# Token-routed gated expert MLP followed by a top-two feed-forward sum

A Trainium2 kernel in Tile, and a series of changes to it. Each change is traced through the code, then its result is given.

The kernel sorts 2048 tokens by expert into 17 passes of 128 rows, 13 with a single expert and 4 made of four 32-row units. For each pass GpSimd gathers the rows by indirect DMA, SP loads the expert matrices into seven `mp` slots, TensorE transposes and multiplies, ScalarE applies Silu, VectorE takes the statistics of the layer norms, and the rows are scattered to `out`. The normalised result is transposed into `hT2`, and the generators `ffn(0)` and `ffn(1)`, advanced by `step()` between and after the passes, run the feed-forward over 1024 tokens each, with a seven-product block scheme in the first layer and gated sums into eight rows in `acc` and `accT`. Semaphores are derived from the recorded accesses of each tile, and a slot of a tag is reused only after every access of the tile that held it.

## The reference

~~~python
import numpy as np
import jax
import jax.numpy as jnp
def _softmax(x, axis=-1):
    return jax.nn.softmax(x, axis=axis)
def _gelu(x):
    return jax.nn.gelu(x, approximate=True)
def _silu(x):
    return jax.nn.silu(x)
def _sigmoid(x):
    return jax.nn.sigmoid(x)
def _layernorm(x, axis=-1, eps=1e-05):
    m = jnp.mean(x, axis=axis, keepdims=True)
    v = jnp.var(x, axis=axis, keepdims=True)
    return (x - m) / jnp.sqrt(v + eps)
def _scatter_add(tgt, idx, src, axis=0):
    return tgt.at[idx].add(src)
def _segment_sum(src, seg, n):
    return jax.ops.segment_sum(src, seg, n)
kernel_name = 'mk_flamingo_gated_d1_seqx_r4_244abd'
def setup_inputs(seed: int=0):
    np.random.seed(seed)
    _w = jnp.asarray
    def _rec_inputs():
        import jax
        import jax.numpy as jnp
        _rk = jax.random.key(seed)
        x = -0.000125 + 0.9999 * jax.random.normal(jax.random.fold_in(_rk, 1), (4, 512, 512), jnp.float32)
        _lenS = 512 - jax.random.randint(jax.random.fold_in(_rk, 7), (4,), 0, max(1, 512 // 4) + 1, jnp.int32)
        _lenS2 = 512 - jax.random.randint(jax.random.fold_in(_rk, 8), (4,), 0, max(1, 512 // 4) + 1, jnp.int32)
        itok_BxS_13_99985 = jax.random.randint(jax.random.fold_in(_rk, 11), (4, 512), 13, 99986, jnp.int32)
        _ctx_2048P = jax.random.normal(jax.random.fold_in(_rk, 12), (4, 16, 512), jnp.float32)
        _ctx_2048c = jax.random.dirichlet(jax.random.fold_in(_rk, 512), 0.3 * jnp.ones((16,), jnp.float32), (4, 512))
        _ctx_2048t = jnp.einsum('bsk,bkd->bsd', _ctx_2048c, _ctx_2048P)
        _ctx_2048t = _ctx_2048t * jax.lax.rsqrt(jnp.mean(jnp.square(_ctx_2048t)) + 1e-12) * 0.953939
        ctx_2048 = 6.82029e-06 + 0.0200006 * (_ctx_2048t + 0.3 * jax.random.normal(jax.random.fold_in(_rk, 612), (4, 512, 512), jnp.float32))
        _g = jax.random.normal(jax.random.fold_in(_rk, 9001), (2, 1), jnp.float32)
        _g = jnp.sign(_g) * jnp.maximum(jnp.abs(_g), 1.0) + (_g == 0) * 1.0
        g_xattn = _g[0]
        g_ffn = _g[1]
        return (x, itok_BxS_13_99985, ctx_2048, g_xattn, g_ffn)
    x, itok_BxS_13_99985, ctx_2048, g_xattn, g_ffn = _rec_inputs()
    def _L0_xattn_setup():
        import jax, jax.numpy as jnp
        import numpy as np
        B, S, D = (4, 1024, 512)
        E = 4
        F = 2048 // E
        VOCAB = 25000
        key = jax.random.key(seed)
        k1, k2, k3, k4, k5 = jax.random.split(key, 5)
        hidden_states = jax.random.normal(k1, (B, S, D), dtype=jnp.float32)
        token_ids = jax.random.randint(k2, (B, S), 0, VOCAB, dtype=jnp.int64)
        Wg = jax.random.normal(k3, (E, F, D), dtype=jnp.float32) * 0.02
        Wu = jax.random.normal(k4, (E, F, D), dtype=jnp.float32) * 0.02
        Wd = jax.random.normal(k5, (E, D, F), dtype=jnp.float32) * 0.02
        return {'hidden_states': hidden_states, 'token_ids': token_ids, 'Wg': Wg, 'Wu': Wu, 'Wd': Wd}
    _L0_xattn_all = _L0_xattn_setup()
    _L0_xattn_in = {k: v for k, v in _L0_xattn_all.items() if k in ()}
    del _L0_xattn_all
    def _L0_ffn_setup():
        import jax, jax.numpy as jnp
        import numpy as np
        TOP_K = 2
        key = jax.random.key(seed)
        ks = jax.random.split(key, 5)
        B, S, D, INTER, E = (4, 512, 512, 512, 8)
        x = jax.random.normal(ks[0], (B, S, D), dtype=jnp.float32)
        w1 = jax.random.normal(ks[1], (INTER, D), dtype=jnp.float32) * (1.0 / np.sqrt(D))
        w3 = jax.random.normal(ks[2], (INTER, INTER), dtype=jnp.float32) * (1.0 / np.sqrt(INTER))
        w2 = jax.random.normal(ks[3], (D, INTER), dtype=jnp.float32) * (1.0 / np.sqrt(INTER))
        wr = jax.random.normal(ks[4], (E, D), dtype=jnp.float32) * (1.0 / np.sqrt(D))
        return {'x': x, 'w1': w1, 'w3': w3, 'w2': w2, 'wr': wr}
    _L0_ffn_all = _L0_ffn_setup()
    _L0_ffn_in = {k: v for k, v in _L0_ffn_all.items() if k in ('w1', 'w3', 'w2', 'wr')}
    del _L0_ffn_all
    return {'x': x, 'itok_BxS_13_99985': itok_BxS_13_99985, 'ctx_2048': ctx_2048, 'g_xattn': g_xattn, 'g_ffn': g_ffn, 'L0_ffn_w1': _L0_ffn_in['w1'], 'L0_ffn_w3': _L0_ffn_in['w3'], 'L0_ffn_w2': _L0_ffn_in['w2'], 'L0_ffn_wr': _L0_ffn_in['wr']}
def reference(x, itok_BxS_13_99985, ctx_2048, g_xattn, g_ffn, L0_ffn_w1, L0_ffn_w3, L0_ffn_w2, L0_ffn_wr):
    import jax
    import jax.numpy as jnp
    def _L0_xattn_ref(hidden_states, token_ids, Wg, Wu, Wd):
        import jax, jax.numpy as jnp
        import numpy as np
        B, S, D = (4, 1024, 512)
        E = 4
        F = 2048 // E
        VOCAB = 25000
        tokens_per_expert = VOCAB // E
        tid = jnp.clip(token_ids, 0, VOCAB - 1)
        expert_ids = jnp.minimum(tid // tokens_per_expert, E - 1)
        out = jnp.zeros_like(hidden_states)
        for e in range(E):
            g = jax.nn.silu(jnp.einsum('bsd,fd->bsf', hidden_states, Wg[e]))
            u = jnp.einsum('bsd,fd->bsf', hidden_states, Wu[e])
            y = jnp.einsum('bsf,df->bsd', g * u, Wd[e])
            out = jnp.where((expert_ids == e)[..., None], y, out)
        return out
    def _L0_ffn_ref(x, w1, w3, w2, wr):
        import jax, jax.numpy as jnp
        import numpy as np
        TOP_K = 2
        B, S, D = x.shape
        xr = x.reshape(-1, D)
        route_probs = jax.nn.softmax(xr @ wr.T, axis=-1)
        routes_k, indices_k = jax.lax.top_k(route_probs, TOP_K)
        gates = routes_k / jnp.sum(routes_k, axis=-1, keepdims=True)
        h = jax.nn.silu(xr @ w1.T)
        h = jax.nn.silu(h @ w3.T)
        h = h @ w2.T
        out = jnp.zeros_like(xr)
        for k in range(TOP_K):
            out = out.at[indices_k[:, k]].add(gates[:, k:k + 1] * h)
        return out.reshape(B, S, D)
    x = x + jnp.tanh(g_xattn[0]) * _L0_xattn_ref(_layernorm(x, axis=-1), itok_BxS_13_99985, ctx_2048, ctx_2048, ctx_2048)
    x = x + jnp.tanh(g_ffn[0]) * _L0_ffn_ref(_layernorm(x, axis=-1), L0_ffn_w1, L0_ffn_w3, L0_ffn_w2, L0_ffn_wr)
    return x
~~~

## The kernel

This version passes the check below.

~~~python
from contextlib import ExitStack
import concourse.bass as bass
import concourse.tile as tile
from concourse import mybir
from concourse.masks import make_identity
from concourse._compat import with_exitstack
F32 = mybir.dt.float32
BF16 = mybir.dt.bfloat16
F16 = mybir.dt.float16
I32 = mybir.dt.int32
I16 = mybir.dt.int16
AF = mybir.ActivationFunctionType
ALU = mybir.AluOpType
AX = mybir.AxisListType
SP = mybir.EngineType.SP
ACT = mybir.EngineType.Activation
P = 128
EPS = 1e-5
BOUNDS = (6250.0, 12500.0, 18750.0)
@with_exitstack
def tile_gated_moe_ffn(
    ctx: ExitStack,
    tc: tile.TileContext,
    x: bass.AP,
    ids: bass.AP,
    ctxT: bass.AP,
    g_xattn: bass.AP,
    g_ffn: bass.AP,
    w1T: bass.AP,
    w3T: bass.AP,
    w2T: bass.AP,
    wrT: bass.AP,
    out: bass.AP,
):
    nc = tc.nc
    NT, D = x.shape
    E = ctxT.shape[0] // D
    NR = 8
    Q = wrT.shape[1]
    KC = D // P
    NJ = NT // P
    NP = NJ + 1
    NF = NJ - (E - 1)
    G = P // Q
    assert E == 4 and G == 4
    TB = 1024
    NB = NT // TB
    HB = TB // 2
    TT = HB // P
    assert NB == 2 and KC == 4
    const = ctx.enter_context(tc.tile_pool(name="const", bufs=1))
    MP = 7
    mp = ctx.enter_context(tc.tile_pool(name="mp", bufs=MP))
    xp = ctx.enter_context(tc.tile_pool(name="xp", bufs=6))
    work = ctx.enter_context(tc.tile_pool(name="work", bufs=3))
    small = ctx.enter_context(tc.tile_pool(name="small", bufs=4))
    ps_mm = ctx.enter_context(tc.tile_pool(name="ps_mm", bufs=2, space=bass.MemoryType.PSUM))
    ps_x = ctx.enter_context(tc.tile_pool(name="ps_x", bufs=2, space=bass.MemoryType.PSUM))
    ps_y = ctx.enter_context(tc.tile_pool(name="ps_y", bufs=1, space=bass.MemoryType.PSUM))
    ps_tp = ctx.enter_context(tc.tile_pool(name="ps_tp", bufs=2, space=bass.MemoryType.PSUM))
    ps_acc = ctx.enter_context(tc.tile_pool(name="ps_acc", bufs=1, space=bass.MemoryType.PSUM))
    positions = ExitStack()
    pos = positions.enter_context(tc.tile_pool(name="pos", bufs=1))
    on_the_way = {
        "lane", "atlane12", "atlane4", "passes", "what", "place", "over", "rank_in", "incl",
        "keep", "cum", "hot", "before", "later", "stepped", "behind", "ones", "place0", "number",
        "idt", "pad", "psum", "padded", "lanes", "inpass",
    }
    def ct_(shape, dtype, name):
        if name in on_the_way:
            return pos.tile(list(shape), dtype, tag=name, name=name)
        return const.tile(list(shape), dtype, tag=name, name=name)
    idt = ct_([P, NJ], I32, "idt")
    nc.sync.dma_start(idt, ids)
    gates = ct_([P, 2], F32, "gates")
    def load_w(src, name):
        w = ffp.tile([P, KC, src.shape[1]], F32, tag=name, name=name)
        nc.sync.dma_start(w, src.rearrange("(k p) f -> p k f", p=P))
        return w
    cum = ct_([P, E + 1, NJ], BF16, "cum")
    nc.vector.memset(cum[:, 0, :], 1.0)
    nc.vector.memset(cum[:, E, :], 0.0)
    ones = ct_([P, P], BF16, "ones")
    nc.vector.memset(ones, 1.0)
    keep = ct_([P, E, NJ], F32, "keep")
    nc.vector.memset(keep, 1.0)
    nc.vector.memset(keep[:, :, 0:1], 0.0)
    ones_f = ct_([P, 2 * E], F32, "ones_f")
    nc.vector.memset(ones_f, 1.0)
    extra = ct_([P, 2, E], F32, "extra")
    nc.vector.memset(extra[:, 0, :], 0.0)
    nc.vector.memset(extra[:, 1, :], float(Q - 1))
    whole = ct_([P, 2, E], I32, "whole")
    nc.vector.memset(whole[:, 0, :], -P)
    nc.vector.memset(whole[:, 1, :], -Q)
    cut = ct_([P, 2 * E + 1], F32, "cut")
    nc.vector.memset(cut, 0.0)
    bounds = ct_([P, E - 1], F32, "bounds")
    for e in range(1, E):
        nc.vector.memset(bounds[:, e - 1 : e], BOUNDS[e - 1])
    steps = ct_([P, 2 * E - 1], F32, "steps")
    nc.vector.memset(steps, float(D))
    nc.vector.memset(steps[:, E - 1 : E], float(-(E - 1) * D))
    before = ct_([P, P], BF16, "before")
    nc.gpsimd.memset(before, -1.0)
    nc.gpsimd.affine_select(
        out=before, in_=before, pattern=[[-1, P]], compare_op=ALU.is_ge,
        fill=0.0, base=0, channel_multiplier=1,
    )
    H = 12
    lane = ct_([P, P, H], I16, "lane")
    nc.gpsimd.iota(lane, pattern=[[1, P], [0, H]], base=0, channel_multiplier=0)
    passes = ct_([P, NP, NJ], I16, "passes")
    nc.gpsimd.iota(passes, pattern=[[P, NP], [0, NJ]], base=0, channel_multiplier=0)
    number = ct_([P, NJ], F16, "number")
    nc.gpsimd.iota(
        number, pattern=[[1, NJ]], base=1, channel_multiplier=NJ,
        allow_small_or_imprecise_dtypes=True,
    )
    NU = NF + (NP - NF) * G
    place0 = ct_([P, NU], F32, "place0")
    nc.gpsimd.iota(
        place0[:, 0:NF], pattern=[[P, NF]], base=0, channel_multiplier=0,
        allow_small_or_imprecise_dtypes=True,
    )
    nc.gpsimd.iota(
        place0[:, NF:NU], pattern=[[Q, NU - NF]], base=NF * P, channel_multiplier=0,
        allow_small_or_imprecise_dtypes=True,
    )
    ident = ct_([P, P], F32, "ident")
    make_identity(nc, ident)
    rank = ct_([P, TT, NR], F32, "rank")
    for e in range(NR):
        nc.gpsimd.memset(rank[:, :, e : e + 1], float(NR - e))
    tg = ct_([P, 2], F32, "tg")
    nc.scalar.activation(tg, ones_f[:, 0:2], AF.Silu)
    nc.vector.tensor_tensor(
        cum[:, 1:E, :],
        idt.unsqueeze(1).to_broadcast([P, E - 1, NJ]),
        bounds.unsqueeze(2).to_broadcast([P, E - 1, NJ]),
        ALU.is_ge,
    )
    hot = ct_([P, E, NJ], BF16, "hot")
    nc.vector.tensor_sub(hot, cum[:, 0:E, :], cum[:, 1 : E + 1, :])
    cnt = ps_mm.tile([P, 2, E, NJ], F32, tag="mm", name="cnt")
    nc.tensor.matmul(cnt[:, 0], ones, hot, start=True, stop=True)
    nc.tensor.matmul(cnt[:, 1], before, hot, start=True, stop=True)
    idle = ps_mm.tile([P, D], F32, tag="mm", name="idle")
    def busy(n):
        for _ in range(n):
            nc.tensor.matmul(idle, ones, ones.unsqueeze(1).to_broadcast([P, D // P, P]), start=True, stop=True)
    busy(10)
    incl = ct_([P, E, NJ], F32, "incl")
    nc.vector.tensor_tensor_scan(
        incl.rearrange("p e j -> p (e j)"),
        keep.rearrange("p e j -> p (e j)"),
        cnt[:, 0].rearrange("p e j -> p (e j)"),
        0.0, ALU.mult, ALU.add,
    )
    num = ct_([P, 2, E], I32, "num")
    nc.vector.tensor_tensor(
        num, incl[:, :, NJ - 1].unsqueeze(1).to_broadcast([P, 2, E]), extra, ALU.add
    )
    size = ct_([P, 3, E], I32, "size")
    nc.vector.tensor_tensor(size[:, 0:3:2, :], num, whole, ALU.bitwise_and)
    nc.vector.tensor_sub(size[:, 1, :], size[:, 2, :], size[:, 0, :])
    def wide(a):
        return a.unsqueeze(2).to_broadcast([P, E, NJ])
    rank_in = ct_([P, E, NJ], F32, "rank_in")
    nc.vector.tensor_add(rank_in, incl, cnt[:, 1])
    nc.vector.tensor_tensor_scan(
        cut[:, 1 : 2 * E + 1], ones_f, size[:, 0:2, :].rearrange("p h e -> p (h e)"),
        0.0, ALU.mult, ALU.add,
    )
    over = ct_([P, E, NJ], F32, "over")
    nc.vector.tensor_tensor(over, rank_in, wide(size[:, 0, :]), ALU.is_ge)
    jump = ct_([P, E], F32, "jump")
    nc.vector.tensor_sub(jump, cut[:, E : 2 * E], cut[:, 1 : E + 1])
    place = ct_([P, E, NJ], F32, "place")
    nc.vector.tensor_tensor(place, rank_in, wide(cut[:, 0:E]), ALU.add)
    nc.vector.tensor_tensor(over, over, wide(jump), ALU.mult)
    start = ct_([P, 2 * E - 1], F32, "start")
    nc.vector.scalar_tensor_tensor(start, cut[:, 1 : 2 * E], 0.0, steps, ALU.is_le, ALU.mult)
    nc.vector.tensor_add(place, place, over)
    which0 = ct_([P, 1], I32, "which0")
    with nc.allow_low_precision("whole numbers below 4096"):
        nc.vector.tensor_reduce(which0, start, AX.X, ALU.add)
    nc.vector.tensor_mul(place, place, hot)
    padded = ct_([P, NJ], I16, "padded")
    with nc.allow_low_precision("whole numbers below 4096"):
        nc.vector.tensor_reduce(padded, place.rearrange("p e j -> p j e"), AX.X, ALU.add)
    lanes = ct_([P, NJ], I16, "lanes")
    nc.vector.tensor_single_scalar(lanes, padded, P - 1, op=ALU.bitwise_and)
    inpass = ct_([P, NJ], I16, "inpass")
    nc.vector.tensor_single_scalar(inpass, padded, -P, op=ALU.bitwise_and)
    atlane = [ct_([P, P, n], F16, f"atlane{n}") for n in (H, NJ - H)]
    def at_lane(h):
        j, n = (0, H) if h == 0 else (H, NJ - H)
        return nc.vector.tensor_tensor(
            atlane[h],
            lane[:, :, 0:n],
            lanes[:, j : j + n].unsqueeze(1).to_broadcast([P, P, n]),
            ALU.is_equal,
        )
    at_lane(0)
    what = ct_([P, NP, NJ], F16, "what")
    nc.vector.tensor_tensor(
        what, passes, inpass.unsqueeze(1).to_broadcast([P, NP, NJ]), ALU.is_equal
    )
    nc.vector.tensor_tensor(
        what, what, number.unsqueeze(1).to_broadcast([P, NP, NJ]), ALU.mult
    )
    at_lane(1)
    tok = ps_x.tile([P, NP], F32, tag="x", name="tok")
    for j in range(NJ):
        nc.tensor.matmul(
            tok, atlane[j // H][:, :, j % H], what[:, :, j], start=(j == 0), stop=(j == NJ - 1)
        )
    which = ct_([P, NU], I32, "which")
    later = ct_([P, 2 * E, NU], F32, "later")
    stepped = ct_([P, 2 * E - 1, NU], F32, "stepped")
    busy(21)
    from_row = ct_([P, NP], I32, "from_row")
    nc.vector.tensor_scalar(from_row, tok, -1.0, 0.0, ALU.add, ALU.max)
    nc.vector.tensor_tensor(
        later,
        place0.unsqueeze(1).to_broadcast([P, 2 * E, NU]),
        cut[:, 1 : 2 * E + 1].unsqueeze(2).to_broadcast([P, 2 * E, NU]),
        ALU.is_ge,
    )
    nc.vector.tensor_tensor(
        stepped,
        later[:, 0 : 2 * E - 1],
        steps.unsqueeze(2).to_broadcast([P, 2 * E - 1, NU]),
        ALU.mult,
    )
    with nc.allow_low_precision("whole numbers below 4096"):
        nc.vector.tensor_reduce(which, stepped.rearrange("p e n -> p n e"), AX.X, ALU.add)
    first = ct_([P, NU - NF], I32, "first")
    to_row = ct_([P, NP], I32, "to_row")
    def row_tables():
        pad = ct_([P, NP], F32, "pad")
        nc.vector.tensor_scalar(pad, tok, 1.0, float(4 * NT), ALU.is_lt, ALU.mult)
        nc.vector.scalar_tensor_tensor(to_row, tok, -1.0, pad, ALU.add, ALU.add)
        pads = ct_([P, E], F32, "pads")
        nc.vector.tensor_sub(pads, size[:, 2, :], num[:, 0, :])
        behind = ct_([P, E, NU - NF], F32, "behind")
        nc.vector.tensor_tensor(
            behind,
            later[:, E : 2 * E, NF:NU],
            pads.unsqueeze(2).to_broadcast([P, E, NU - NF]),
            ALU.mult,
        )
        psum = ct_([P, NU - NF], F32, "psum")
        nc.vector.tensor_reduce(psum, behind.rearrange("p e n -> p n e"), AX.X, ALU.add)
        nc.vector.tensor_sub(psum, place0[:, NF:NU], psum)
        nc.vector.tensor_scalar(
            first, psum, float(-NS * P), float(HB), ALU.add, ALU.min
        )
    NS = NF // 4 * 4
    assert NS == (NB * 2 - 1) * TT and E * (Q - 1) <= NF * P - NS * P
    hT2 = [ct_([P, G, KC, P], F32, f"hT2_{b}") for b in range(NB * 2 - 1)]
    hT2.append(ct_([P, KC, HB + Q], F32, "hT2_last"))
    def inputs(b):
        if b < NB * 2 - 1:
            return hT2[b].rearrange("p g k c -> p k g c")
        return hT2[b][:, :, 0:HB].rearrange("p k (g c) -> p k g c", g=TT)
    s1 = ct_([P, KC, TB], F32, "s1")
    acc = ps_acc.tile([P, D], F32, tag="acc", name="acc")
    accT = ps_acc.tile([P, KC, NR], F32, tag="acc", name="accT")
    aT = ct_([P, KC, Q], F32, "aT")
    nc.gpsimd.memset(aT, 0.0)
    x_first = ct_([P, P], F32, "x_first")
    nc.gpsimd.memset(x_first, 0.0)
    def moments(xt, name, mv=None):
        st = small.tile([P, 6], F32, tag="st", name=f"st_{name}")
        nc.vector.bn_stats(st, xt)
        if mv is None:
            mv = small.tile([P, 2], F32, tag="mv", name=f"mv_{name}")
        nc.vector.bn_aggr(mv, st)
        return mv
    def inverse_roots(var, name):
        n = var.shape[1]
        v, r, q, w, rs = (
            small.tile([P, n], F32, tag=f"{t}{n}", name=f"{t}_{name}") for t in ("v", "r", "q", "w", "rs")
        )
        def square():
            if n == 1:
                nc.vector.scalar_tensor_tensor(q, r, v, r, ALU.mult, ALU.mult)
            else:
                nc.vector.tensor_mul(q, r, r)
                nc.vector.tensor_mul(q, q, v)
        nc.vector.tensor_scalar_add(v, var, EPS)
        nc.vector.tensor_scalar(
            r.bitcast(I32), v.bitcast(I32), -0.5, float(0x5F3759DF), ALU.mult, ALU.add
        )
        square()
        nc.vector.tensor_scalar(w, q, 0.375, -1.25, ALU.mult, ALU.add)
        nc.vector.tensor_mul(w, w, q)
        nc.vector.scalar_tensor_tensor(r, w, 1.875, r, ALU.add, ALU.mult)
        square()
        nc.vector.tensor_scalar(q, q, -0.5, 1.5, ALU.mult, ALU.add)
        nc.vector.tensor_mul(rs, r, q)
        return rs
    def transposed(h, name):
        tp = ps_tp.tile([P, KC * P], F32, tag="tp", name=f"tp_{name}")
        for k in range(KC):
            nc.tensor.transpose(tp[:, k * P : (k + 1) * P], h[:, k * P : (k + 1) * P], ident)
        return tp
    order = [0, 1, 2, 3, 4, 5, 6, 7, 8, NF, 9, 10, NF + 1, 11, NF + 2, 12, NF + 3]
    assert sorted(order) == list(range(NP))
    xs, x1s, mvs, rss, hs, hTs, gTs, gs, hs2, mats = {}, {}, {}, {}, {}, {}, {}, {}, {}, {}
    pairs, scaled = {}, {}
    def gather(p):
        xt = xp.tile([P, D], F32, tag="x", name=f"x_{p}")
        nc.gpsimd.indirect_dma_start(
            out=xt,
            out_offset=None,
            in_=x,
            in_offset=bass.IndirectOffsetOnAxis(ap=from_row[:, p : p + 1], axis=0),
        )
        xs[p] = xt
    def pair(p):
        if p not in pairs:
            pairs[p] = small.tile([P, 2, 2], F32, tag="mvs", name=f"mvs_{p}")
        return pairs[p]
    def centre(p):
        i = order.index(p)
        mvs[p] = moments(xs[p], f"a{p}", pair(order[i - 3])[:, 1] if i >= 3 else None)
        hs[p] = work.tile([P, D], F32, tag="h", bufs=3, name=f"h_a{p}")
        nc.vector.tensor_scalar(hs[p], xs[p], mvs[p][:, 0:1], None, ALU.subtract)
    def scale(p):
        rss[p] = inverse_roots(mvs.pop(p)[:, 1:2], f"a{p}")
    def turn_in(p):
        tp = transposed(hs.pop(p), f"a{p}")
        hTs[p] = work.tile([P, KC * P], F32, tag="hT", bufs=2, name=f"hT_{p}")
        nc.scalar.copy(hTs[p], tp)
    def first_in(p):
        st = small.tile([P, 6], F32, tag="st", name=f"st_a{p}")
        nc.vector.bn_stats(st, xs[p])
        mvs[p] = small.tile([P, 2], F32, tag="mv", name=f"mv_a{p}")
        nc.vector.bn_aggr(mvs[p], st)
        hTs[p] = work.tile([P, KC * P], F32, tag="hT", bufs=2, name=f"hT_{p}")
        n = D // 2
        for i in range(2):
            h = work.tile([P, n], F32, tag="h", bufs=3, name=f"h_a{p}_{i}")
            nc.vector.tensor_scalar(
                h, xs[p][:, i * n : (i + 1) * n], mvs[p][:, 0:1], None, ALU.subtract
            )
            tp = ps_tp.tile([P, n], F32, tag="tp", name=f"tp_a{p}_{i}")
            for k in range(n // P):
                nc.tensor.transpose(tp[:, k * P : (k + 1) * P], h[:, k * P : (k + 1) * P], ident)
            nc.scalar.copy(hTs[p][:, i * n : (i + 1) * n], tp)
    units = [
        (p, i)
        for p in order
        for i in (range(p, p + 1) if p < NF else range(NF + (p - NF) * G, NF + (p - NF + 1) * G))
    ]
    loaded = []
    def load(n):
        for p, i in units[len(loaded) : len(loaded) + n]:
            at = nc.values_load(
                look_up(i),
                engines=[SP],
                min_val=0,
                max_val=(E - 1) * D,
                skip_runtime_bounds_check_because="an expert's number, times D",
            )
            m = mp.tile([P, KC, D], F32, tag="m", name=f"m_{i}")
            nc.sync.dma_start(m, ctxT[bass.ds(at, D), :].rearrange("(k p) f -> p k f", p=P))
            mats.setdefault(p, []).append(m)
            loaded.append(p)
    def load_free(i):
        n = len(loaded)
        while n < len(units) and (n < MP or order.index(units[n - MP][0]) < i):
            n += 1
        load(n - len(loaded))
    def expert_product(out_ps, lhs, p, inside=None):
        n = P // len(mats[p])
        for k in range(KC):
            if k == KC - 1 and inside is not None:
                inside()
            for i, m in enumerate(mats[p]):
                nc.tensor.matmul(
                    out_ps[i * n : (i + 1) * n, :],
                    lhs[:, k * P + i * n : k * P + (i + 1) * n],
                    m[:, k, :],
                    start=(k == 0),
                    stop=(k == KC - 1),
                )
    def up(p, inside=None):
        z = ps_mm.tile([P, D], F32, tag="mm", name=f"z_{p}")
        expert_product(z, hTs.pop(p), p, inside)
        g = work.tile([P, D], F32, tag="g", bufs=2, name=f"g_{p}")
        rs = rss.pop(p)
        nc.scalar.activation(g, z, AF.Silu, scale=rs)
        nc.vector.scalar_tensor_tensor(g, z, rs, g, ALU.mult, ALU.mult)
        gs[p] = g
    def turn_mid(p):
        tp = transposed(gs.pop(p), f"g{p}")
        gT = work.tile([P, KC * P], F32, tag="gT", bufs=2, name=f"gT_{p}")
        nc.scalar.copy(gT, tp)
        gTs[p] = gT
    def down(p):
        y = ps_mm.tile([P, D], F32, tag="mm", name=f"y_{p}")
        expert_product(y, gTs.pop(p), p)
        mats.pop(p)
        xt = xs.pop(p)
        nc.vector.scalar_tensor_tensor(xt, y, tg[:, 0:1], xt, ALU.mult, ALU.add)
        nc.gpsimd.indirect_dma_start(
            out=out,
            out_offset=bass.IndirectOffsetOnAxis(ap=to_row[:, p : p + 1], axis=0),
            in_=xt,
            in_offset=None,
            bounds_check=NT - 1,
            oob_is_err=False,
        )
        x1s[p] = xt
    def norms(p_in, p_out):
        if p_out is None:
            return
        xt = x1s[p_out]
        mv = pair(p_out)
        moments(xt, f"f{p_out}", mv[:, 0])
        n = 1 if p_in is None else 2
        rs = inverse_roots(mv[:, 0:n, 1], f"f{p_out}")
        if p_in is not None:
            rss[p_in] = rs[:, 1:2]
        if p_out < NS:
            shift = small.tile([P, 1], F32, tag="shift", name=f"shift_{p_out}")
            nc.vector.scalar_tensor_tensor(
                shift, mv[:, 0, 0:1], -1.0, rs[:, 0:1], ALU.mult, ALU.mult
            )
            scaled[p_out] = rs[:, 0:1], shift
            return
        h = work.tile([P, D], F32, tag="h", bufs=3, name=f"h_f{p_out}")
        nc.vector.tensor_scalar(h, x1s.pop(p_out), mv[:, 0, 0:1], rs[:, 0:1], ALU.subtract, ALU.mult)
        hs2[p_out] = h
    def norm_out(p):
        rs, shift = scaled.pop(p)
        h = work.tile([P, D], F32, tag="h", bufs=3, name=f"h_f{p}")
        nc.scalar.activation(h, x1s.pop(p), AF.Identity, bias=shift, scale=rs)
        hs2[p] = h
    turned_sets = {}
    def turned_set(b):
        if b not in turned_sets:
            if b < 2:
                part = s1.rearrange("p k t -> p (k t)")[:, b * KC * HB : (b + 1) * KC * HB]
                turned_sets[b] = part.rearrange("p (q c) -> p q c", q=4)
            else:
                turned_sets[b] = ffp.tile([P, 4, KC * P], F32, tag="w2", name="turned_2")
        return turned_sets[b]
    def turn_set(p):
        b, i = divmod(p, 4)
        nc.vector.transpose(
            turned_set(b).rearrange("p q (k i t) -> p k q i t", i=4, t=Q)[:, :, :, i, :],
            hs2.pop(p).rearrange("p (k q t) -> p k q t", k=KC, q=4),
        )
    def exchange(b):
        for q in range(4):
            for g in range(G):
                nc.sync.dma_start(
                    hT2[b][q * Q : (q + 1) * Q, g].rearrange("p k c -> p (k c)"),
                    turned_set(b)[g * Q : (g + 1) * Q, q, :],
                )
    def turn_out(p):
        tp = transposed(hs2.pop(p), f"f{p}").rearrange("p (k t) -> p k t", k=KC)
        if p < NF:
            nc.scalar.copy(hT2[-1][:, :, (p - NS) * P : (p - NS + 1) * P], tp)
            return
        for i in range(G):
            n = (p - NF) * G + i
            place = (NF - NS) * P + n * Q
            at = nc.values_load(
                first[0:1, n : n + 1],
                engines=[ACT],
                min_val=min(place - E * (Q - 1), HB),
                max_val=min(place, HB),
                skip_runtime_bounds_check_because="its place less at most E (Q - 1) pads, at most HB",
            )
            nc.scalar.copy(hT2[-1][:, :, bass.ds(at, Q)], tp[:, :, i * Q : (i + 1) * Q])
    def route(b, lt):
        def st(name, shape=(P, TT, NR)):
            return small.tile(list(shape), F32, tag=name, name=f"{name}_{b}")
        def wide(a):
            return a.unsqueeze(2).to_broadcast([P, TT, NR])
        def first_max(src, i):
            mx = st(f"mx{i}", (P, TT))
            nc.vector.tensor_reduce(mx, src, AX.X, ALU.max)
            oh = st(f"oh{i}")
            nc.vector.tensor_tensor(oh, src, wide(mx), ALU.is_equal)
            nc.vector.tensor_mul(oh, oh, rank)
            rk = st(f"rk{i}", (P, TT))
            nc.vector.tensor_reduce(rk, oh, AX.X, ALU.max)
            nc.vector.tensor_tensor(oh, oh, wide(rk), ALU.is_equal)
            return mx, oh
        l1 = lt[:, :, 0:NR]
        m1, oh1 = first_max(l1, 1)
        l2 = st("l2")
        nc.vector.scalar_tensor_tensor(l2, oh1, -1e30, l1, ALU.mult, ALU.add)
        m2, oh2 = first_max(l2, 2)
        d = st("d", (P, TT))
        nc.vector.tensor_sub(d, m1, m2)
        half = st("half", (P, TT))
        nc.scalar.activation(half, d, AF.Tanh, scale=0.5)
        p1 = st("p1", (P, TT))
        nc.vector.tensor_scalar(p1, half, 0.5, 0.5, ALU.mult, ALU.add)
        p2 = st("p2", (P, TT))
        nc.vector.tensor_scalar(p2, half, -0.5, 0.5, ALU.mult, ALU.add)
        g = small.tile([P, TT, Q], F32, tag="g", bufs=2, name=f"g_{b}")
        nc.gpsimd.memset(g, 0.0)
        nc.vector.tensor_tensor(oh1, oh1, wide(p1), ALU.mult)
        nc.vector.tensor_tensor(oh2, oh2, wide(p2), ALU.mult)
        nc.vector.tensor_add(g[:, :, 0:NR], oh1, oh2)
        return g
    def sums_of_w1():
        h = D // 2
        a11, a12 = w1[:, 0:2, 0:h], w1[:, 2:4, 0:h]
        a21, a22 = w1[:, 0:2, h:D], w1[:, 2:4, h:D]
        ss = [ffp.tile([P, 2, h], F32, tag=f"S{i}", name=f"S{i}") for i in (1, 2, 4)]
        ss.insert(2, a21)
        w1_sums.extend((a11, a12, a22, ss))
        nc.vector.tensor_add(ss[0], a21, a22)
        yield
        nc.vector.tensor_sub(ss[1], ss[0], a11)
        yield
        nc.vector.tensor_sub(ss[2], a11, a21)
        yield
        nc.vector.tensor_sub(ss[3], a12, ss[1])
        yield
    def sums_of_hT(b):
        lgs = [logits(b, half) for half in range(2)]
        left, right = inputs(2 * b), inputs(2 * b + 1)
        b11, b12, b21, b22 = left[:, 0:2], right[:, 0:2], left[:, 2:4], right[:, 2:4]
        ts = [
            ffp.tile([P, 2, TT, P], F32, tag=f"T{i}", name=f"T{i}_{b}") for i in range(1, 5)
        ]
        nc.vector.tensor_sub(ts[0], b12, b11)
        lts[b] = [turned(b, half, lg) for half, lg in enumerate(lgs)]
        nc.vector.tensor_sub(ts[1], b22, ts[0])
        nc.vector.tensor_sub(ts[2], b22, b12)
        nc.vector.tensor_sub(ts[3], b21, ts[1])
        return b11, b21, b22, ts
    def first_layer(b):
        a11, a12, a22, (sa1, sa2, sa3, sa4) = w1_sums
        b11, b21, b22, (t1, t2, t3, t4) = hT_sums[b]
        xs_, c1s, u2s, ys, c7s = {}, {}, {}, {}, {}
        late = []
        def product(out_ps, a, bb, c, start):
            for k in range(2):
                nc.tensor.matmul(
                    out_ps,
                    a[:, k, c * P : (c + 1) * P],
                    bb[:, k],
                    start=start and k == 0,
                    stop=k == 1,
                    skip_group_check=True,
                )
        def kept(ps, name, c):
            t = ffp.tile([P, HB], F32, tag=name, name=f"{name}_{b}_{c}")
            nc.scalar.copy(t, ps)
            return t
        def active(m, half, ps, other=None):
            to = s1[:, m, half * HB : (half + 1) * HB]
            if other is not None:
                nc.vector.tensor_add(to, ps, other)
                late.append(to)
            else:
                nc.scalar.activation(to, ps, AF.Silu)
        def catch_up():
            for to in late:
                nc.scalar.activation(to, to, AF.Silu)
            late.clear()
        def p1(c):
            xs_[c] = ps_x.tile([P, HB], F32, tag="x", name=f"X_{b}_{c}")
            product(xs_[c], a11, b11, c, True)
            c1s[c] = kept(xs_[c], "c1", c)
        def p2(c):
            z = ps_mm.tile([P, HB], F32, tag="mm", name=f"Z_{b}_{c}")
            product(z, a12, b21, c, True)
            active(c, 0, z, c1s.pop(c))
        def p6(c):
            product(xs_[c], sa2, t2, c, False)
            u2s[c] = kept(xs_[c], "u2", c)
        def p7(c):
            ys[c] = ps_y.tile([P, HB], F32, tag="y", name=f"Y_{b}_{c}")
            product(ys[c], sa3, t3, c, True)
            c7s[c] = kept(ys[c], "c7", c)
        def p5(c):
            product(xs_[c], sa1, t1, c, False)
            active(2 + c, 1, xs_[c], c7s.pop(c))
        def p4(c):
            product(ys[c], a22, t4, c, False)
            active(2 + c, 0, ys.pop(c), u2s.pop(c))
        def p3(c):
            product(xs_[c], sa4, b22, c, False)
            active(c, 1, xs_.pop(c))
        todo = [
            (p1, 0), (p2, 0), (p1, 1), (p2, 1), (p6, 0), (p7, 0), (p5, 0),
            (p4, 0), (p3, 0), (p6, 1), (p7, 1), (p5, 1), (p4, 1), (p3, 1),
        ]
        for i, (f, c) in enumerate(todo):
            f(c)
            if i % 2 == 1:
                yield
                catch_up()
    def logits(b, half):
        lg = ps_x.tile([P, P], F32, tag="x", name=f"lg_{b}_{half}")
        for k in range(KC):
            cols = inputs(2 * b + half)[:, k]
            for i in range(P // Q):
                nc.tensor.matmul(
                    lg[i * Q : (i + 1) * Q, :],
                    wr[:, k, :],
                    cols[:, :, i * Q : (i + 1) * Q],
                    start=(k == 0),
                    stop=(k == KC - 1),
                )
        return lg
    def turned(b, half, lg):
        lt = small.tile([P, TT, Q], F32, tag="lt", bufs=2, name=f"lt_{b}_{half}")
        nc.vector.transpose(lt.rearrange("p t q -> p (t q)"), lg)
        return lt
    def ffn(b):
        yield from first_layer(b)
        for half in range(2):
            yield from second_layer(2 * b + half, route(2 * b + half, lts[b][half]))
    NH = 2 * NB
    def second_layer(b, g):
        c_b = b % 2 * HB
        def gated(t, half=None):
            c0, n = (0, D) if half is None else (half * D // 2, D // 2)
            v = ps_mm.tile([P, n], F32, tag="mm", name=f"v_{b}_{t}_{c0}")
            for k in range(KC):
                nc.tensor.matmul(
                    v,
                    s1[:, k, c_b + t * P : c_b + (t + 1) * P],
                    w3[:, k, c0 : c0 + n],
                    start=(k == 0),
                    stop=(k == KC - 1),
                )
            s2 = work.tile([P, n], F32, tag="s2", bufs=5, name=f"s2_{b}_{t}_{c0}")
            nc.scalar.activation(s2, v, AF.Silu)
            return s2
        def add(t, s2):
            nc.tensor.matmul(
                acc[t * Q : (t + 1) * Q, :],
                g[:, t, :],
                s2,
                start=(b == 0),
                stop=(b == NH - 1 if t < TT - 2 else b == NH - 2),
            )
        def pay():
            for f, t, s2 in owed:
                f(t, s2)
            owed.clear()
        def add_turned(t, k, s2):
            nc.tensor.matmul(
                accT[:, k, :],
                s2,
                g[:, t, 0:NR],
                start=(t == TT - 2 and k == 0),
                stop=(t == TT - 1 and k == KC - 1),
                skip_group_check=True,
            )
        s2s = []
        if b < NH - 1:
            for t in range(TT):
                s2s.append(gated(t))
                if t == 0:
                    pay()
                yield
            owed.extend((add, t, s2s[t]) for t in range(TT))
            return
        for t in range(TT - 1):
            s2s.append(gated(t))
            if t == 0:
                pay()
            yield
        for t in range(TT - 2):
            add(t, s2s[t])
        a = work.tile([P, D], F32, tag="g", bufs=2, name="a")
        nc.scalar.copy(a, acc)
        half0 = gated(TT - 1, 0)
        for k in range(KC):
            add_turned(TT - 2, k, s2s[TT - 2][:, k * P : (k + 1) * P])
        tp = transposed(a, "sum")
        nc.vector.tensor_reduce(
            aT[:, :, 0:NR],
            tp.rearrange("p (k t q) -> p k q t", k=KC, t=TT)[:, :, 0:NR, :],
            AX.X,
            ALU.add,
        )
        def finish(i, s2):
            n = KC // 2
            for k in range(n):
                add_turned(TT - 1, i * n + k, s2[:, k * P : (k + 1) * P])
            ks = slice(i * n, (i + 1) * n)
            nc.vector.tensor_add(aT[:, ks, 0:NR], aT[:, ks, 0:NR], accT[:, ks, :])
        finish(0, half0)
        half1 = gated(TT - 1, 1)
        out_product(0, KC // 2)
        finish(1, half1)
    o = []
    def out_product(i0, i1):
        if not o:
            o.append(ps_mm.tile([P, P], F32, tag="mm", name="o"))
        for i in range(i0, i1):
            for k in range(KC):
                nc.tensor.matmul(
                    o[0][k * Q : (k + 1) * Q, :],
                    aT[:, i, :],
                    w2[:, i, k * P : (k + 1) * P],
                    start=(i == 0),
                    stop=(i == KC - 1),
                )
    SHORT = 1
    running, hT_sums, lts, w1_sums = [], {}, {}, []
    def step():
        if running:
            r = next(running[0], 0)
            if r == 0:
                running.pop(0)
            if r in (0, SHORT):
                step()
    row_tables()
    positions.close()
    ffp = ctx.enter_context(tc.tile_pool(name="ffp", bufs=1))
    held = ct_([P, NU], I32, "held")
    def look_up(i):
        return which0[0:1, :] if i == order[0] else held[0:1, i : i + 1]
    load(1)
    gather(order[0])
    one = slice(order[1], order[1] + 1)
    nc.gpsimd.tensor_copy(held[0:1, one], which[0:1, one])
    load(1)
    for i in range(1, 5):
        gather(order[i])
    rest = slice(order[1] + 1, NU)
    nc.gpsimd.tensor_copy(held[0:1, rest], which[0:1, rest])
    first_in(order[0])
    scale(order[0])
    centre(order[1])
    scale(order[1])
    load(1)
    nc.sync.dma_start(gates[:, 0:1], g_xattn.to_broadcast([P, 1]))
    nc.sync.dma_start(gates[:, 1:2], g_ffn.to_broadcast([P, 1]))
    load(1)
    up(order[0], inside=lambda: turn_in(order[1]))
    centre(order[2])
    scale(order[2])
    up(order[1], inside=lambda: turn_mid(order[0]))
    turn_in(order[2])
    centre(order[3])
    nc.scalar.activation(tg, gates, AF.Tanh)
    down(order[0])
    turn_mid(order[1])
    norms(order[3], order[0])
    load(1)
    summing = sums_of_w1()
    owed = []
    for i in range(2, NP + 2):
        before_last = order[i - 2]
        if before_last == 7:
            turn_set(7)
            exchange(1)
        if i < NP:
            up(order[i])
        if i + 1 < NP:
            turn_in(order[i + 1])
        if before_last < NS and before_last != 7:
            norm_out(before_last)
        if i + 2 < NP:
            centre(order[i + 2])
        if i + 3 < NP:
            gather(order[i + 3])
        if before_last == 11:
            turn_set(before_last)
        if i <= NP:
            down(order[i - 1])
        load_free(i)
        if before_last == 11:
            exchange(2)
        if before_last >= NS:
            turn_out(before_last)
        if i == 11:
            turn_mid(order[i])
            hT_sums[0] = sums_of_hT(0)
            running.append(ffn(0))
        step()
        if i <= NP:
            norms(order[i + 2] if i + 2 < NP else None, order[i - 1])
        if i > NP:
            step()
        if 6 <= i < 10:
            next(summing)
        if i == 3:
            w1 = load_w(w1T, "w1")
            wr = load_w(wrT, "wr")
        if i == 12:
            w3 = load_w(w3T, "w3")
        if i == 16:
            w2 = load_w(w2T, "w2")
        if i < NP and i != 11:
            turn_mid(order[i])
        if i == 8:
            norm_out(order[i - 1])
        if i == NP + 1:
            hT_sums[1] = sums_of_hT(1)
            running.append(ffn(1))
        if i != 11:
            step()
        if before_last in hs2:
            turn_set(before_last)
            if before_last == 3:
                exchange(0)
    fetched = False
    while running:
        step()
        if not fetched and len(running) == 1:
            for k in range(KC):
                nc.sync.dma_start(x_first[k * Q : k * Q + NR, :], out[0:NR, k * P : (k + 1) * P])
            fetched = True
    out_product(KC // 2, KC)
    ob = work.tile([P, P], F32, tag="ob", bufs=1, name="ob")
    nc.vector.scalar_tensor_tensor(ob, o[0], tg[:, 1:2], x_first, ALU.mult, ALU.add)
    for k in range(KC):
        eng = nc.sync if k % 2 == 0 else nc.scalar
        eng.dma_start(out[0:NR, k * P : (k + 1) * P], ob[k * Q : k * Q + NR, :])
def kernel(
    x, itok_BxS_13_99985, ctx_2048, g_xattn, g_ffn, L0_ffn_w1, L0_ffn_w3, L0_ffn_w2, L0_ffn_wr
):
    import numpy as np
    import concourse.bacc as bacc
    from concourse.bass_utils import run_bass_kernel_spmd
    x = np.asarray(x)
    B, S, D = x.shape
    c = np.asarray(ctx_2048)
    given = {
        "x": x.reshape(B * S, D),
        "ids": np.asarray(itok_BxS_13_99985).reshape(P, -1),
        "ctxT": c.transpose(0, 2, 1).reshape(-1, D),
        "g_xattn": np.asarray(g_xattn).reshape(1, 1),
        "g_ffn": np.asarray(g_ffn).reshape(1, 1),
        "w1T": np.asarray(L0_ffn_w1).T,
        "w3T": np.asarray(L0_ffn_w3).T,
        "w2T": np.asarray(L0_ffn_w2).T,
        "wrT": np.pad(np.asarray(L0_ffn_wr).T, ((0, 0), (0, 32 - len(L0_ffn_wr)))),
    }
    nc = bacc.Bacc("TRN2", target_bir_lowering=False, num_devices=1)
    arrays, args = {}, []
    for name, a in given.items():
        a = np.ascontiguousarray(a)
        arrays[f"in_{name}_dram"] = a
        args.append(
            nc.dram_tensor(
                f"in_{name}_dram", a.shape, mybir.dt.from_np(a.dtype), kind="ExternalInput"
            ).ap()
        )
    args.append(nc.dram_tensor("out_0_dram", (B * S, D), F32, kind="ExternalOutput").ap())
    with tile.TileContext(nc) as tc, tc.manual_schedule():
        tile_gated_moe_ffn(tc, *args)
    r = run_bass_kernel_spmd(nc, [arrays], core_ids=[0])
    return np.asarray(r.results[0]["out_0_dram"]).reshape(B, S, D)
~~~

## The check

Each version is built for the chip and then run in the instruction-level simulator with its race detector on. The run must end, and the outputs must be finite and agree with the reference within bounds. A version can fail by a data race (a PSUM bank conflict among them), a semaphore race, a deadlock, NaN or inf, wrong values, a read of memory that it has not written, or a refusal by the build. The simulator fills memory that was never written with NaN and refuses most reads of bytes that still belong to an earlier tile. Tile gives a tile its slot at its first write; tiles of one tag take their slots in the order in which the code first writes them, while other ready work may be reordered; a deadlock over slots is found when the kernel is built.

## Change 1, to the kernel above

~~~diff
--- before.py
+++ after.py
@@ -761,21 +761,20 @@
     owed = []
     for i in range(2, NP + 2):
         before_last = order[i - 2]
-        if before_last == 7:
-            turn_set(7)
-            exchange(1)
         if i < NP:
             up(order[i])
         if i + 1 < NP:
             turn_in(order[i + 1])
-        if before_last < NS and before_last != 7:
+        if before_last < NS:
             norm_out(before_last)
         if i + 2 < NP:
             centre(order[i + 2])
         if i + 3 < NP:
             gather(order[i + 3])
-        if before_last == 11:
+        if before_last in (7, 11):
             turn_set(before_last)
+        if before_last == 7:
+            exchange(1)
         if i <= NP:
             down(order[i - 1])
         load_free(i)
@@ -783,10 +782,6 @@
             exchange(2)
         if before_last >= NS:
             turn_out(before_last)
-        if i == 11:
-            turn_mid(order[i])
-            hT_sums[0] = sums_of_hT(0)
-            running.append(ffn(0))
         step()
         if i <= NP:
             norms(order[i + 2] if i + 2 < NP else None, order[i - 1])
@@ -801,19 +796,21 @@
             w3 = load_w(w3T, "w3")
         if i == 16:
             w2 = load_w(w2T, "w2")
-        if i < NP and i != 11:
+        if i < NP:
             turn_mid(order[i])
-        if i == 8:
-            norm_out(order[i - 1])
+        if i == 11:
+            hT_sums[0] = sums_of_hT(0)
+            running.append(ffn(0))
         if i == NP + 1:
             hT_sums[1] = sums_of_hT(1)
             running.append(ffn(1))
-        if i != 11:
-            step()
+        step()
         if before_last in hs2:
             turn_set(before_last)
             if before_last == 3:
                 exchange(0)
+        if i in (13, 15):
+            step()
     fetched = False
     while running:
         step()
~~~

The change moves turn_set(7) and exchange(1) behind norm_out(7), now in iteration 9, starts ffn(0) after turn_mid in iteration 11, and adds a step() in iterations 13 and 15. Two things are to be checked: whether exchange(1) fills hT2[1] from finished turned_set(1) rows before sums_of_hT(0) reads it, and whether ffn(0) is through with T1 to T4 and lt before sums_of_hT(1) rewrites them.

`turn_set(p)` writes quarter `p % 4` of `turned_set(p // 4)`. Passes 4, 5 and 6 get it at the end of iterations 6, 7 and 8. Pass 7 gets it in iteration 9, after `norm_out(7)` sets `hs2[7]` from the `scaled[7]` that `norms` stored in iteration 8; `hs2.pop` keeps the later `if before_last in hs2` from repeating it. `exchange(1)` follows with 16 DMAs, four q by four g, 32 rows each, which fill `hT2[1]`. They read the transposes' bytes and so wait for them by semaphore, and `sums_of_hT(0)` in iteration 11 in turn waits for the DMAs.

`ffn(0)` yields 7 times in `first_layer` and 4 times in each `second_layer`, 15 in all. Iteration 11 steps once, iterations 12, 14, 16 and 17 twice, 13 and 15 three times: 15 steps. The first `step()` of iteration 18 ends the generator.

The reads of T1 to T4 end with step 7, in iteration 14, and `route` takes `lts[0][1]` in step 12, in iteration 16. `sums_of_hT(1)` comes in iteration 18, so no reader of those slots is still to come.

Verdict: it passes the check.

Result: the version passed the check.

## Change 2, on top of change 1

~~~diff
--- before.py
+++ after.py
@@ -307,7 +307,7 @@
         for k in range(KC):
             nc.tensor.transpose(tp[:, k * P : (k + 1) * P], h[:, k * P : (k + 1) * P], ident)
         return tp
-    order = [0, 1, 2, 3, 4, 5, 6, 7, 8, NF, 9, 10, NF + 1, 11, NF + 2, 12, NF + 3]
+    order = [0, 1, 2, 3, 4, 5, 6, 7, 8, NF, 9, NF + 1, 10, NF + 2, 11, 12, NF + 3]
     assert sorted(order) == list(range(NP))
     xs, x1s, mvs, rss, hs, hTs, gTs, gs, hs2, mats = {}, {}, {}, {}, {}, {}, {}, {}, {}, {}
     pairs, scaled = {}, {}
@@ -371,8 +371,13 @@
             mats.setdefault(p, []).append(m)
             loaded.append(p)
     def load_free(i):
+        ahead = order[: i + 4]
         n = len(loaded)
-        while n < len(units) and (n < MP or order.index(units[n - MP][0]) < i):
+        while (
+            n < len(units)
+            and units[n][0] in ahead
+            and (n < MP or order.index(units[n - MP][0]) < i)
+        ):
             n += 1
         load(n - len(loaded))
     def expert_product(out_ps, lhs, p, inside=None):
@@ -759,6 +764,7 @@
     load(1)
     summing = sums_of_w1()
     owed = []
+    first_step = 11
     for i in range(2, NP + 2):
         before_last = order[i - 2]
         if i < NP:
@@ -773,44 +779,39 @@
             gather(order[i + 3])
         if before_last in (7, 11):
             turn_set(before_last)
-        if before_last == 7:
-            exchange(1)
+            exchange(before_last // 4)
         if i <= NP:
             down(order[i - 1])
         load_free(i)
-        if before_last == 11:
-            exchange(2)
         if before_last >= NS:
             turn_out(before_last)
-        step()
         if i <= NP:
             norms(order[i + 2] if i + 2 < NP else None, order[i - 1])
+        if before_last < NS and before_last in hs2:
+            turn_set(before_last)
+            if before_last == 3:
+                exchange(0)
+        if i == first_step:
+            hT_sums[0] = sums_of_hT(0)
+            running.append(ffn(0))
+        step()
         if i > NP:
             step()
         if 6 <= i < 10:
             next(summing)
-        if i == 3:
+        if i == 2:
             w1 = load_w(w1T, "w1")
             wr = load_w(wrT, "wr")
-        if i == 12:
+        if i == 9:
             w3 = load_w(w3T, "w3")
         if i == 16:
             w2 = load_w(w2T, "w2")
         if i < NP:
             turn_mid(order[i])
-        if i == 11:
-            hT_sums[0] = sums_of_hT(0)
-            running.append(ffn(0))
         if i == NP + 1:
             hT_sums[1] = sums_of_hT(1)
             running.append(ffn(1))
         step()
-        if before_last in hs2:
-            turn_set(before_last)
-            if before_last == 3:
-                exchange(0)
-        if i in (13, 15):
-            step()
     fetched = False
     while running:
         step()
~~~

The change reorders the later passes, limits load_free to passes in order[: i + 4], and moves the turn_set, exchange, step and weight-load calls within the loop. Two things are to be checked: whether mats holds every matrix of a pass when up calls expert_product for it, and whether exchange(2) has read all of turned_2 before load_w writes w2 into the slot of that tag.

The 29 units are 0 to 8 for passes 0 to 8, then four for pass 13, one for 9, four for 14, one for 10, four for 15, one each for 11 and 12, four for 16. Five are loaded before the loop. `load_free(2)` to `load_free(14)` raise the count to 6, 7, 8, 9, 13, 14, 15, 16, 20, 21, 25, 26 and 29.

`up(order[i])` follows `load_free(i - 1)`. Passes 2 to 8 need 3 to 9 units and find 5, 6, 7, 8, 9, 13 and 14. Passes 13, 9, 14, 10, 15, 11, 12 and 16 need 13, 14, 18, 19, 23, 24, 25 and 29 and find 15, 16, 20, 21, 25, 26, 29 and 29. Each list in `mats` is complete, and from unit 7 on the unit seven places back belongs to a pass whose `down` already stands in the code.

`turned_2` receives passes 8, 9 and 10 in iterations 10, 12 and 14. In iteration 16 pass 11 follows, then `exchange(2)` with its 16 DMAs, and only then `load_w(w2T, "w2")`. The tag has one slot, so the load's first write waits for all sixteen reads.

Verdict: it passes the check.

Result: the version passed the check.

## Change 3, on top of change 1

~~~diff
--- before.py
+++ after.py
@@ -715,7 +715,8 @@
                     stop=(i == KC - 1),
                 )
     SHORT = 1
-    running, hT_sums, lts, w1_sums = [], {}, {}, []
+    last = {b: max(i for i, p in enumerate(order) if min(p // (TB // P), NB - 1) == b) for b in range(NB)}
+    running, hT_sums, lts, w1_sums, turning = [], {}, {}, [], []
     def step():
         if running:
             r = next(running[0], 0)
@@ -729,7 +730,7 @@
     held = ct_([P, NU], I32, "held")
     def look_up(i):
         return which0[0:1, :] if i == order[0] else held[0:1, i : i + 1]
-    load(1)
+    load(order[0])
     gather(order[0])
     one = slice(order[1], order[1] + 1)
     nc.gpsimd.tensor_copy(held[0:1, one], which[0:1, one])
~~~

The change adds the dictionary last and the list turning, and replaces the first load(1) with load(order[0]). Two things are to be checked: whether mats holds the matrices of each pass by the time up calls expert_product for it, and whether every values_load through look_up reads an entry of which0 or held that has already been written.

`order[0]` is 0, so `load(order[0])` takes the empty slice `units[0:0]` and loads nothing. The `load(1)` after the first copy into `held` then brings unit 0, the one after `scale(order[1])` unit 1, and the one after the `gates` DMAs unit 2. `up(order[0])` and `up(order[1])` come after these three. The `load(1)` before the loop brings unit 3, and `up(order[2])` in iteration 2 uses unit 2.

`load_free(2)` starts at 4. Units 4 to 6 pass by `n < MP`, and units 7 and 8 because units 0 and 1 belong to positions below 2. The count becomes 9, the same as from a start of 5, so every later load falls where it did in the version it starts from.

`look_up(0)` returns `which0`, written by `tensor_reduce` well before any load. Column 1 of `held` is written by the copy of `one`, and columns 2 to 28 by the copy of `rest`. Unit 0 is loaded between the two copies and reads neither; units 1 to 28 are loaded after both. Column 0 of `held` is never read.

Verdict: it passes the check.

Result: the version passed the check.

## Change 4, on top of change 2

~~~diff
--- before.py
+++ after.py
@@ -327,7 +327,7 @@
     def centre(p):
         i = order.index(p)
         mvs[p] = moments(xs[p], f"a{p}", pair(order[i - 3])[:, 1] if i >= 3 else None)
-        hs[p] = work.tile([P, D], F32, tag="h", bufs=3, name=f"h_a{p}")
+        hs[p] = work.tile([P, D], F32, tag="h", bufs=4, name=f"h_a{p}")
         nc.vector.tensor_scalar(hs[p], xs[p], mvs[p][:, 0:1], None, ALU.subtract)
     def scale(p):
         rss[p] = inverse_roots(mvs.pop(p)[:, 1:2], f"a{p}")
@@ -343,7 +343,7 @@
         hTs[p] = work.tile([P, KC * P], F32, tag="hT", bufs=2, name=f"hT_{p}")
         n = D // 2
         for i in range(2):
-            h = work.tile([P, n], F32, tag="h", bufs=3, name=f"h_a{p}_{i}")
+            h = work.tile([P, n], F32, tag="h", bufs=4, name=f"h_a{p}_{i}")
             nc.vector.tensor_scalar(
                 h, xs[p][:, i * n : (i + 1) * n], mvs[p][:, 0:1], None, ALU.subtract
             )
@@ -438,12 +438,12 @@
             )
             scaled[p_out] = rs[:, 0:1], shift
             return
-        h = work.tile([P, D], F32, tag="h", bufs=3, name=f"h_f{p_out}")
+        h = work.tile([P, D], F32, tag="h", bufs=4, name=f"h_f{p_out}")
         nc.vector.tensor_scalar(h, x1s.pop(p_out), mv[:, 0, 0:1], rs[:, 0:1], ALU.subtract, ALU.mult)
         hs2[p_out] = h
     def norm_out(p):
         rs, shift = scaled.pop(p)
-        h = work.tile([P, D], F32, tag="h", bufs=3, name=f"h_f{p}")
+        h = work.tile([P, D], F32, tag="h", bufs=4, name=f"h_f{p}")
         nc.scalar.activation(h, x1s.pop(p), AF.Identity, bias=shift, scale=rs)
         hs2[p] = h
     turned_sets = {}
~~~

The change raises bufs from 3 to 4 for the work tiles of tag h in centre, first_in, norms and norm_out. Two things are to be checked: whether all tiles allocated under tag h ask for the same number of slots, and whether the work pool with its fourth h slot fits in SBUF beside const, mp, xp, small and ffp.

Tag `h` occurs in four `work.tile` calls: in `centre`, `first_in`, `norms` and `norm_out`. All four now carry `bufs=4`, and the slot is the 2 KiB row of a `[P, D]` tile, into which the half-width tiles of `first_in` fit. The tag has one slot count, so this place holds.

A tile's row is rounded up to 32 bytes. When `ffp` opens, `positions.close()` has returned `pos`, and five SBUF pools stay open. `const` takes 24 KiB for three `hT2` sets, 8.5 for `hT2_last`, 16 for `s1` and 2.625 for small tables, 51.125 in all. `mp` takes 56, `xp` 12 and `small` 6.25. `work` takes 8 for `h`, 12 for `hT`, `g` and `gT`, 10 for `s2` and 0.5 for `ob`, 30.5 in all. The sum is 155.875 KiB.

`ffp` needs 24 for `w1`, `w3` and `w2`, 0.5 for `wr`, 6 for `S1`, `S2` and `S4`, 16 for T1 to T4 and 6 for `c1`, `u2` and `c7`: 52.5. Together that is 208.375 KiB. The Trainium skill's SBUF page leaves 224 less 16, or 208, so `ffp` cannot be placed.

Verdict: the build refuses it.

Result: the version was refused by the build.

~~~text
ValueError: Not enough space for pool "ffp" with 52.5 kb per partition, max_allocated=0 in MemoryType.SB. There was 51.96875 kb per partition left
  Pool allocated at kernel.py:733
  line 860, in kernel: tile_gated_moe_ffn(tc, *args)
~~~

## Change 5, on top of change 2

~~~diff
--- before.py
+++ after.py
@@ -471,7 +471,8 @@
     def turn_out(p):
         tp = transposed(hs2.pop(p), f"f{p}").rearrange("p (k t) -> p k t", k=KC)
         if p < NF:
-            nc.scalar.copy(hT2[-1][:, :, (p - NS) * P : (p - NS + 1) * P], tp)
+            t = p - NS
+            nc.scalar.copy(hT2[-1][:, :, t * P : (t + 1) * P], tp)
             return
         for i in range(G):
             n = (p - NF) * G + i
@@ -522,8 +523,7 @@
         h = D // 2
         a11, a12 = w1[:, 0:2, 0:h], w1[:, 2:4, 0:h]
         a21, a22 = w1[:, 0:2, h:D], w1[:, 2:4, h:D]
-        ss = [ffp.tile([P, 2, h], F32, tag=f"S{i}", name=f"S{i}") for i in (1, 2, 4)]
-        ss.insert(2, a21)
+        ss = [ffp.tile([P, 2, h], F32, tag=f"S{i}", name=f"S{i}") for i in range(1, 5)]
         w1_sums.extend((a11, a12, a22, ss))
         nc.vector.tensor_add(ss[0], a21, a22)
         yield
~~~

The change names the column index t in turn_out and gives ss[2] its own ffp tile S3, where the difference a11 - a21 was formerly written over a21. Two things are to be checked: whether ffp with the added S3 tile fits in SBUF beside the other open pools, and whether first_layer unpacks ss so that sa3 is a11 - a21.

`ffp` is opened after `positions.close()`, beside `const`, `mp`, `xp`, `work` and `small`, with each tile's row rounded up to 32 bytes. `const` holds 24 KiB for three `hT2` sets, 8.5 for `hT2_last`, 16 for `s1` and 2.625 for small tables: 51.125. `mp` takes 7 × 8 = 56, `xp` 6 × 2 = 12, `small` 6.25. `work` takes 6 for `h`, 12 for `hT`, `g` and `gT`, 10 for `s2` and 0.5 for `ob`: 28.5. The sum is 153.875 KiB.

`ffp` needs 24 for `w1`, `w3` and `w2`, 0.5 for `wr`, 16 for T1 to T4, 6 for `c1`, `u2` and `c7`, and now 4 × 2 = 8 for `S1` to `S4`: 54.5. The total is 208.375 KiB. By the Trainium skill's SBUF page 224 KiB less the 16 KiB descriptor scratch leaves 208, so the pool does not fit.

The list `ss` is S1, S2, S3, S4 in order, `nc.vector.tensor_sub(ss[2], a11, a21)` writes the third, and `first_layer` unpacks the third as `sa3`. The values would be right, but the build stops when `ffp` is placed.

Verdict: the build refuses it.

Result: the version was refused by the build.

~~~text
ValueError: Not enough space for pool "ffp" with 54.5 kb per partition, max_allocated=0 in MemoryType.SB. There was 53.96875 kb per partition left
  Pool allocated at kernel.py:733
  line 860, in kernel: tile_gated_moe_ffn(tc, *args)
~~~
